# A change to a kernel

A Trainium2 kernel in Tile for eight cores. Each change is traced through the code before it is run; then its result is given, and at the end why.

## The inputs

From the reference program:

~~~python
kernel_name = 'mk_adaln_d1_jaxref_r8_e971c3'
~~~

The reference program's inputs, by name, type and shape, before any split over the cores:

~~~text
L0_attn_x: bfloat16 [1, 2048, 256]
L0_attn_w_qa: bfloat16 [256, 96]
L0_attn_q_a_norm_w: bfloat16 [96]
L0_attn_w_qb: bfloat16 [96, 3072]
L0_attn_w_kva: bfloat16 [256, 128]
L0_attn_kv_a_norm_w: bfloat16 [64]
L0_attn_w_kvb: bfloat16 [64, 4096]
L0_attn_w_o: bfloat16 [2048, 256]
L0_ffn_w_gate: bfloat16 [256, 8]
L0_ffn_wi_0: bfloat16 [8, 256, 128]
L0_ffn_wi_1: bfloat16 [8, 256, 128]
L0_ffn_wo: bfloat16 [8, 128, 256]
L0_c: bfloat16 [1, 256]
L0_wmod: bfloat16 [256, 1536]
~~~

## The kernel

This version passes the check below.

~~~python
import numpy as np
import ml_dtypes
import concourse.bass as bass
from concourse import mybir
BF = mybir.dt.bfloat16
F32 = mybir.dt.float32
ALU = mybir.AluOpType
ACTF = mybir.ActivationFunctionType
GROUPS = [list(range(8))]
S, D, H, NB = 2048, 256, 16, 16
QL, KL, DN, DR = 96, 64, 128, 64
SCALE = 1.0 / np.sqrt(192.0)
def input_shard_spec():
    ax = ("core_a", "core_b", "hbm")
    return {
        "L0_attn_w_qb": (None, ax),
        "L0_attn_w_kvb": (None, ax),
        "L0_attn_w_o": (ax, None),
    }
def _tables():
    inv = (1.0 / (10000.0 ** (np.arange(0, DR, 2, dtype=np.float32) / DR))).astype(np.float32)
    fr = np.outer(np.arange(S, dtype=np.float32), inv)
    emb = np.concatenate((fr, fr), -1)
    cos, sin = np.cos(emb), np.sin(emb)
    tok = np.concatenate((cos, sin), -1).reshape(2, 8, 8, 16, 128)
    tok = tok.transpose(2, 1, 3, 0, 4).reshape(8, 128, 2, 128)
    tra = np.stack((cos.T, sin.T), 1)
    con = np.zeros((128, 10, 128), np.float32)
    con[:, 0] = np.eye(128)
    con[:, 1] = np.triu(np.ones((128, 128)))
    for e in range(8):
        con[e, 2 + e, :] = 1.0
    b = ml_dtypes.bfloat16
    return tok.astype(b), tra.astype(b), con.astype(b)
def kernel(tc, ins, outs):
    nc = tc.nc
    out = outs[0][0]
    x = ins["L0_attn_x"][0]
    tok_np, tra_np, con_np = _tables()
    tok_d = nc.inline_tensor(tok_np, name="tok_tab")
    tra_d = nc.inline_tensor(tra_np, name="tra_tab")
    con_d = nc.inline_tensor(con_np, name="con_tab")
    with tc.sbuf_pool(name="w", bufs=1) as wp, tc.sbuf_pool(name="a", bufs=2) as ap_, \
            tc.psum_pool(name="ps", bufs=1) as pp:
        def wt(shape, dt=BF, name=None):
            return wp.tile(shape, dt, name=name)
        def mm_ps(shape, dt=F32):
            return pp.tile(shape, dt, name="mm", tag="mm", bufs=2)
        pid = nc.sync.partition_id()
        xv = x.rearrange("(b r p) d -> r b p d", r=8, p=16)
        idt = wt([128, 2, 128], name="idt")
        esel = wt([128, 8, 128], name="esel")
        xt = [wt([128, D], name=f"xt{j}") for j in range(2)]
        xo = [None, wt([64, D], name="xo2"), wt([64, D], name="xo3")]
        cs = wt([128, 2, 128], name="cs")
        cT = wt([128, 2], name="cT")
        wmA = wt([128, 2, 512], name="wmA")
        wmB = wt([128, 2, 1024], name="wmB")
        wcat = wt([128, 2, 288], name="wcat")
        wqb = wt([QL, 384], name="wqb")
        wkvb = wt([KL, 512], name="wkvb")
        wo_a = wt([128, 2, 256], name="wo_a")
        wqn_b = wt([QL, 1], name="wqn_b")
        wkn_b = wt([KL, 1], name="wkn_b")
        wqn = wt([QL, 1], F32, name="wqn")
        wkn = wt([128, 1], F32, name="wkn")
        tra = [wt([128, 2, 1024], name=f"tra{j}") for j in range(2)]
        wg = wt([128, 2, 8], name="wg")
        wi0 = [wt([128, 8, 128], name=f"wi0{k}") for k in range(2)]
        wi1 = [wt([128, 8, 128], name=f"wi1{k}") for k in range(2)]
        wo = wt([128, 8, 256], name="wo")
        wm = ins["L0_wmod"][:, :].rearrange("(k p) n -> p k n", p=128)
        nc.scalar.dma_start(out=cT[:], in_=ins["L0_c"][0].rearrange("(k p) -> p k", p=128))
        nc.scalar.dma_start(out=wmA[:], in_=wm[:, :, 0:512])
        nc.sync.dma_start(out=xt[0][:], in_=xv[bass.ds(pid, 1), 0:8])
        nc.sync.dma_start(out=idt[:], in_=con_d[:, 0:2, :])
        nc.sync.dma_start(out=wcat[:, :, 96:224], in_=ins["L0_attn_w_kva"][:, :].rearrange("(k p) n -> p k n", p=128))
        nc.sync.dma_start(out=wcat[:, :, 0:96], in_=ins["L0_attn_w_qa"][:, :].rearrange("(k p) n -> p k n", p=128))
        nc.sync.dma_start(out=cs[:], in_=tok_d[bass.ds(pid, 1)].rearrange("o p j d -> (o p) j d"))
        nc.sync.dma_start(out=xt[1][:], in_=xv[bass.ds(pid, 1), 8:16])
        nc.gpsimd.dma_start(out=wqn_b[:], in_=ins["L0_attn_q_a_norm_w"][:].rearrange("(p o) -> p o", o=1))
        nc.gpsimd.dma_start(out=wkn_b[:], in_=ins["L0_attn_kv_a_norm_w"][:].rearrange("(p o) -> p o", o=1))
        nc.sync.dma_start(out=wqb[:], in_=ins["L0_attn_w_qb"][:, :])
        nc.sync.dma_start(out=wkvb[:], in_=ins["L0_attn_w_kvb"][:, :])
        nc.sync.dma_start(out=tra[0][64:128], in_=tra_d[:, :, 0:1024])
        def after(dma, dep):
            tc.add_manual_dep(dma.ins, dep.ins.name,
                              mybir.DependencyInfo(mybir.DependencyClass.Sync, mybir.DependencyReason.DATA),
                              reason="bulk load after the gather's operands")
        def bulk1(dep):
            after(nc.sync.dma_start(out=wo_a[:], in_=ins["L0_attn_w_o"][:, :].rearrange("(h p) n -> p h n", p=128)), dep)
            after(nc.sync.dma_start(out=wmB[:], in_=wm[:, :, 512:1536]), dep)
        def bulk2(dep):
            after(nc.sync.dma_start(out=tra[1][64:128], in_=tra_d[:, :, 1024:2048]), dep)
            after(nc.sync.dma_start(out=wg[:], in_=ins["L0_ffn_w_gate"][:, :].rearrange("(k p) n -> p k n", p=128)), dep)
            after(nc.sync.dma_start(out=esel[:], in_=con_d[:, 2:10, :]), dep)
            for i in range(1, 3):
                after(nc.sync.dma_start(out=xo[i][:], in_=xv[bass.ds(pid, 1), 4 * i + 4:4 * i + 8]), dep)
            for k in range(2):
                after(nc.sync.dma_start(out=wi0[k][:], in_=ins["L0_ffn_wi_0"][:, 128 * k:128 * k + 128, :].rearrange("e p m -> p e m")), dep)
                after(nc.sync.dma_start(out=wi1[k][:], in_=ins["L0_ffn_wi_1"][:, 128 * k:128 * k + 128, :].rearrange("e p m -> p e m")), dep)
            after(nc.sync.dma_start(out=wo[:], in_=ins["L0_ffn_wo"][:, :, :].rearrange("e p n -> p e n")), dep)
        ident = idt[:, 0]
        tri = idt[:, 1]
        nhalf = wt([128, 4], F32, name="nhalf")
        nc.gpsimd.memset(nhalf[:], -0.5)
        th = wt([128, 2], F32, name="th")
        nc.scalar.activation(out=th[:], in_=cT[:], func=ACTF.Tanh, scale=0.5)
        sc2 = wt([128, 2], F32, name="sc2")
        nc.vector.scalar_tensor_tensor(out=sc2[:], in0=th[:], scalar=1.0, in1=cT[:], op0=ALU.add, op1=ALU.mult)
        sc = wt([128, 2], name="sc")
        nc.vector.tensor_scalar(out=sc[:], in0=sc2[:], scalar1=0.5, scalar2=None, op0=ALU.mult)
        mod = wt([128, 8], F32, name="mod")
        def modcols(wm_, col0, dst):
            ps = mm_ps([128, 4])
            for m in range(4):
                for k in range(2):
                    nc.tensor.matmul(ps[:, m:m + 1], wm_[:, k, col0 + 128 * m:col0 + 128 * m + 128], sc[:, k:k + 1],
                                     start=(k == 0), stop=(k == 1))
            nc.vector.tensor_copy(out=mod[:, dst:dst + 2], in_=ps[:, 0:2])
            nc.vector.tensor_scalar(out=mod[:, dst + 2:dst + 4], in0=ps[:, 2:4], scalar1=1.0, scalar2=None, op0=ALU.add)
        modcols(wmA, 0, 0)
        def rot_cols(dst, src, n):
            d = dst.rearrange("p k (i two) -> p k i two", two=2)
            s = src.rearrange("p k (i two) -> p k i two", two=2)
            nc.gpsimd.tensor_scalar(out=d[:, :, :, 0], in0=s[:, :, :, 1], scalar1=-1.0, scalar2=0.0, op0=ALU.mult, op1=ALU.add)
            nc.gpsimd.tensor_copy(out=d[:, :, :, 1], in_=s[:, :, :, 0])
        rot_cols(wcat[:, :, 224:288], wcat[:, :, 160:224], 64)
        def ln_stats(src, n, tag):
            st = ap_.tile([n, 6], F32, name="st" + tag)
            nc.vector.bn_stats(out=st[:], in_=src)
            mv = ap_.tile([n, 2], F32, name="mv" + tag)
            nc.vector.bn_aggr(out=mv[:], in_=st[:])
            ve = ap_.tile([n, 1], F32, name="ve" + tag)
            nc.vector.tensor_scalar(out=ve[:], in0=mv[:, 1:2], scalar1=1e-5, scalar2=None, op0=ALU.add)
            rs = ap_.tile([n, 1], F32, name="rs" + tag)
            nc.gpsimd.tensor_tensor(out=rs[:], in0=ve[:], in1=nhalf[0:n, 0:1], op=ALU.pow)
            return mv, rs
        def ln_apply(src, stats, mi, n, ps, tag):
            mv, rs = stats
            xn = ap_.tile([n, 256], BF, name="xn" + tag)
            nc.vector.tensor_scalar(out=xn[:], in0=src, scalar1=mv[:, 0:1], scalar2=rs[:], op0=ALU.subtract, op1=ALU.mult)
            hT = ap_.tile([128, 2, n], BF, name="hT" + tag)
            for k in range(2):
                nc.tensor.transpose(ps[:, k], xn[:, 128 * k:128 * k + 128], ident[0:n, 0:n])
            nc.vector.tensor_scalar(out=hT[:, 0], in0=ps[:, 0], scalar1=mod[:, mi + 2:mi + 3],
                                    scalar2=mod[:, mi:mi + 1], op0=ALU.mult, op1=ALU.add)
            nc.scalar.activation(out=hT[:, 1], in_=ps[:, 1], func=ACTF.Identity, scale=mod[:, mi + 3:mi + 4],
                                 bias=mod[:, mi + 1:mi + 2])
            return hT
        kq = [wt([128, 8, 256], name=f"kq{j}") for j in range(2)]
        va = [wt([128, 8, 72], name=f"va{j}") for j in range(2)]
        wvo_all = wt([128, 8, 256], name="wvo_all")
        nc.vector.memset(wkn[:], 1.0)
        nc.vector.tensor_copy(out=wkn[0:64], in_=wkn_b[:])
        nc.vector.tensor_copy(out=wqn[:], in_=wqn_b[:])
        mine = [wt([128, 256], name=f"mine{j}") for j in range(2)]
        kt = [wt([128, 128], name=f"kt{j}") for j in range(2)]
        kT = [wt([128, 4, 8, 16], name=f"kT{i}") for i in range(4)]
        wq = wt([96, 2, 128], name="wq")
        wr = wt([96, 2, 128], name="wr")
        def big(shape, dt=F32):
            return pp.tile(shape, dt, name="s", tag="s", bufs=2)
        def p1_a(j):
            return ln_stats(xt[j][:], 128, "p")
        def p1_b(j, stats):
            return ln_apply(xt[j][:], stats, 0, 128, mm_ps([128, 2, 128], BF), "p")
        def p1_c(j, hT):
            y = big([128, 288])
            for k in range(2):
                nc.tensor.matmul(y[:], hT[:, k], wcat[:, k], start=(k == 0), stop=(k == 1))
            ss = ap_.tile([128, 2], F32, name="ss")
            junk = ap_.tile([128, 96], F32, name="junk")
            nc.scalar.activation(out=junk[:], in_=y[:, 0:96], func=ACTF.Square, scale=float(96 ** -0.5), accum_out=ss[:, 0:1])
            nc.scalar.activation(out=junk[:, 0:64], in_=y[:, 96:160], func=ACTF.Square, scale=0.125, accum_out=ss[:, 1:2])
            kr = ap_.tile([128, 128], F32, name="kr")
            nc.vector.tensor_tensor(out=kr[:], in0=y[:, 160:288], in1=cs[:, j], op=ALU.mult)
            nc.vector.tensor_tensor(out=kt[j][:, 64:128], in0=kr[:, 0:64], in1=kr[:, 64:128], op=ALU.add)
            nc.vector.tensor_scalar(out=ss[:], in0=ss[:], scalar1=1e-6, scalar2=None, op0=ALU.add)
            rr = ap_.tile([128, 2], F32, name="rr")
            nc.gpsimd.tensor_tensor(out=rr[:], in0=ss[:], in1=nhalf[:, 0:2], op=ALU.pow)
            return y, rr
        def p1_d(j, y, rr):
            qn = ap_.tile([128, 96], BF, name="qn")
            nc.vector.tensor_scalar(out=kt[j][:, 0:64], in0=y[:, 96:160], scalar1=rr[:, 1:2], scalar2=None, op0=ALU.mult)
            nc.vector.tensor_scalar(out=qn[:], in0=y[:, 0:96], scalar1=rr[:, 0:1], scalar2=None, op0=ALU.mult)
            return qn
        def p1_e(j, qn):
            ps = big([128, 2, 128], BF)
            nc.tensor.transpose(ps[:, 0], kt[j][:], ident)
            nc.tensor.transpose(ps[0:96, 1], qn[:], ident)
            nc.vector.tensor_scalar(out=mine[j][:, 0:128], in0=ps[:, 0], scalar1=wkn[:], scalar2=None, op0=ALU.mult)
            return nc.scalar.activation(out=mine[j][0:96, 128:256], in_=ps[0:96, 1], func=ACTF.Copy, scale=wqn[:])
        def gather(j):
            with tc.collective(replica_groups=GROUPS, shared_outs=[kq[j][:], va[j][:]], sems=2) as cc:
                s0, s1 = cc.sems
                i0 = cc.remote_dma_broadcast_einops(kq[j][:], mine[j][:], remote_sem=s0, repeat="R p f -> S p R f")
                i1 = cc.remote_dma_broadcast_einops(va[j][:, :, 0:64], kt[j][:, 0:64], remote_sem=s1,
                                                    repeat="R (b p) l -> S (R p) b l", sizes=dict(p=16))
                cc.wait_inc(s0, i0, acquire=[kq[j][:]])
                cc.wait_inc(s1, i1, acquire=[va[j][:]])
        def kview(i):
            j, c = divmod(i, 2)
            return kq[j][:, :, 0:128].rearrange("q r (b p) -> q b r p", p=16)[:, 4 * c:4 * c + 4]
        def absorb_T():
            ps = mm_ps([128, 4, 128], BF)
            for h in range(2):
                nc.tensor.transpose(ps[:, h, 0:96], wqb[:, 192 * h:192 * h + 128], idt[0:96, 0, 0:96])
                nc.tensor.transpose(ps[:, 2 + h, 0:64], wkvb[:, 256 * h:256 * h + 128], idt[0:64, 0, 0:64])
                nc.tensor.transpose(ps[:, 2 + h, 64:128], wkvb[:, 256 * h + 128:256 * h + 256], idt[0:64, 0, 0:64])
            wT = wt([128, 4, 128], name="wT")
            nc.scalar.copy(out=wT[:, 0:2, 0:96], in_=ps[:, 0:2, 0:96])
            nc.scalar.copy(out=wT[:, 2:4], in_=ps[:, 2:4])
            return wT
        def absorb_mm():
            ps = mm_ps([128, 2, 64])
            for h in range(2):
                nc.tensor.matmul(ps[0:96, h], wT[:, h, 0:96], wT[:, 2 + h, 0:64], start=True, stop=True)
            nc.scalar.copy(out=wq[:, :, 0:64], in_=ps[0:96])
        wog = wt([128, 8, 256], name="wog")
        ga = wt([128, 256], F32, name="ga")
        gb = wt([128, 256], F32, name="gb")
        def late_weights():
            scb = wt([128, 2, 128], name="scb")
            for k in range(2):
                nc.vector.tensor_copy(out=scb[:, k], in_=sc[:, k:k + 1].broadcast_to([128, 128]))
            modcols(wmB, 256, 4)
            yield
            for col0, g, nm in ((0, ga, "ga"), (768, gb, "gb")):
                ps = mm_ps([128, 256])
                for k in range(2):
                    nc.tensor.matmul(ps[:], scb[:, k], wmB[:, k, col0:col0 + 256], start=(k == 0), stop=(k == 1))
                mg = wt([128, 256], F32, name=nm + "m")
                sg = wt([128, 256], F32, name=nm + "s")
                nc.vector.tensor_scalar(out=sg[:], in0=ps[:], scalar1=0.0, scalar2=2.0, op0=ALU.is_ge, op1=ALU.mult)
                nc.vector.tensor_scalar(out=sg[:], in0=sg[:], scalar1=-1.0, scalar2=None, op0=ALU.add)
                nc.vector.tensor_tensor(out=mg[:], in0=ps[:], in1=sg[:], op=ALU.mult)
                nc.vector.scalar_tensor_tensor(out=g[:], in0=mg[:], scalar=0.25, in1=sg[:], op0=ALU.max, op1=ALU.mult)
                yield
            ps = mm_ps([128, 256])
            for h in range(2):
                nc.tensor.matmul(ps[64 * h:64 * h + 64], wT[:, 2 + h, 64:128], wo_a[:, h], start=True, stop=True)
            wkn2 = wt([128, 1], F32, name="wkn2")
            wvo = wt([128, 256], name="wvo")
            nc.vector.tensor_copy(out=wkn2[0:64], in_=wkn_b[:])
            nc.vector.tensor_copy(out=wkn2[64:128], in_=wkn_b[:])
            nc.vector.scalar_tensor_tensor(out=wvo[:], in0=ps[:], scalar=wkn2[:], in1=ga[:], op0=ALU.mult, op1=ALU.mult)
            with tc.collective(replica_groups=GROUPS, shared_outs=[wvo_all[:]], sems=1) as cc:
                inc = cc.remote_dma_broadcast_einops(wvo_all[:], wvo[:], remote_sem=cc.sems[0], repeat="R p f -> S p R f")
                cc.wait_inc(cc.sems[0], inc, acquire=[wvo_all[:]])
            yield
            yield
            for e in range(8):
                nc.gpsimd.tensor_tensor(out=wog[:, e], in0=wo[:, e], in1=gb[:], op=ALU.mult)
        o_in = [wt([128, 8, 128], name="oin0"), wt([64, 8, 128], name="oin2"), wt([64, 8, 128], name="oin3")]
        qts = {}
        def qproj(i):
            j, c = divmod(i, 2)
            qa = kq[j][0:96, :, 128:256].rearrange("q r (b p) -> q b r p", p=16)[:, 4 * c:4 * c + 4]
            qt = ap_.tile([128, 2, 512], BF, name="qt")
            qts[i] = qt
            for h in range(2):
                p1 = mm_ps([128, 512])
                nc.tensor.matmul(p1[:], wq[:, h], qa, start=True, stop=True)
                p2 = mm_ps([128, 512])
                nc.tensor.matmul(p2[:], wr[:, h], qa, start=True, stop=True)
                nc.vector.tensor_tensor(out=qt[:, h], in0=p1[:], in1=tra[j][:, 0, 512 * c:512 * c + 512], op=ALU.mult)
                t2 = ap_.tile([128, 512], BF, name="t2")
                nc.vector.tensor_tensor(out=t2[64:128], in0=p2[64:128], in1=tra[j][64:128, 1, 512 * c:512 * c + 512], op=ALU.mult)
                nc.vector.tensor_tensor(out=qt[64:128, h], in0=qt[64:128, h], in1=t2[64:128], op=ALU.add)
                yield
        def attn(i):
            nkb = 4 * i + 4
            qt = qts[i]
            o = [pp.tile([128, 4, 65], F32, name=f"o{h}") for h in range(2)]
            ps_ = {}
            def av(kb):
                j, b = divmod(kb, 8)
                p = ps_.pop(kb)
                for h in range(2):
                    for sb in range(max(0, kb - 4 * i), 4):
                        nc.tensor.matmul(o[h][:, sb], p[:, h, 128 * sb:128 * sb + 128], va[j][:, b, 0:65],
                                         start=(kb == 0 and sb == 0), stop=(kb == 4 * i + sb), skip_group_check=True)
            for kb in range(nkb):
                q0 = 128 * max(0, kb - 4 * i)
                s = big([128, 2, 512])
                kTb = kT[kb // 4][:, kb % 4].rearrange("q r p -> q (r p)")
                for h in range(2):
                    nc.tensor.matmul(s[:, h, q0:512], kTb, qt[:, h, q0:512], start=True, stop=True)
                p = ap_.tile([128, 2, 512], BF, name="p", bufs=5)
                ps_[kb] = p
                nc.scalar.activation(out=p[:, :, q0:512], in_=s[:, :, q0:512], func=ACTF.Exp, scale=float(SCALE))
                if kb >= 4 * i:
                    for h in range(2):
                        nc.vector.tensor_tensor(out=p[:, h, q0:q0 + 128], in0=p[:, h, q0:q0 + 128], in1=tri, op=ALU.mult)
                yield
                if kb >= 2:
                    av(kb - 2)
            av(nkb - 2)
            av(nkb - 1)
            on = ap_.tile([128, 4, 128], BF, name="on")
            for h in range(2):
                rc = ap_.tile([128, 4, 1], F32, name="rc")
                nc.vector.reciprocal(out=rc[:], in_=o[h][:, :, 64:65])
                nc.vector.tensor_tensor(out=on[:, :, 64 * h:64 * h + 64], in0=o[h][:, :, 0:64],
                                        in1=rc[:].broadcast_to([128, 4, 64]), op=ALU.mult)
            dst = (o_in[0][0:64], o_in[0][64:128], o_in[1][:], o_in[2][:])[i]
            with tc.collective(replica_groups=GROUPS, shared_outs=[dst], sems=1) as cc:
                inc = cc.remote_dma_broadcast_einops(dst, on[:], remote_sem=cc.sems[0],
                                                     rearrange="R (S p) b l -> S (b p) R l", sizes=dict(p=16))
                cc.wait_inc(cc.sems[0], inc, acquire=[dst])
        def owner(w):
            n = (128, 64, 64)[w]
            nb = n // 16
            xs = xt[0] if w == 0 else xo[w]
            tag = f"o{w}"
            def psb(shape, dt=F32):
                return mm_ps(shape, dt) if w < 2 else big(shape, dt)
            oT = ap_.tile([128, 8, n], BF, name="oT" + tag, bufs=1)
            for g in range(2):
                ps = psb([128, 4, n], BF)
                for r in range(4):
                    nc.tensor.transpose(ps[:, r], o_in[w][:, 4 * g + r], ident[0:n, 0:n])
                if g == 0 or w < 2:
                    nc.vector.tensor_copy(out=oT[:, 4 * g:4 * g + 4], in_=ps[:])
                else:
                    nc.scalar.copy(out=oT[:, 4 * g:4 * g + 4], in_=ps[:])
            yield
            ps = psb([n, 256])
            for r in range(8):
                nc.tensor.matmul(ps[:], oT[:, r], wvo_all[:, r], start=(r == 0), stop=(r == 7))
            x1 = ap_.tile([n, 256], F32, name="x1" + tag, bufs=1)
            nc.vector.tensor_tensor(out=x1[:], in0=ps[:], in1=xs[:], op=ALU.add)
            stats = ln_stats(x1[:], n, tag)
            yield
            yield
            hT = ln_apply(x1[:], stats, 4, n, psb([128, 2, n], BF), tag)
            yield
            yield
            lg = psb([n, 8])
            for k in range(2):
                nc.tensor.matmul(lg[:], hT[:, k], wg[:, k], start=(k == 0), stop=(k == 1))
            ls = ap_.tile([n, 8], F32, name="ls" + tag)
            nc.vector.tensor_copy(out=ls[:], in_=lg[:])
            m8 = ap_.tile([n, 8], F32, name="m8" + tag)
            nc.vector.max(out=m8[:], in_=ls[:])
            ex = ap_.tile([n, 8], F32, name="ex" + tag)
            nc.vector.tensor_scalar(out=ex[:], in0=ls[:], scalar1=m8[:, 0:1], scalar2=None, op0=ALU.subtract)
            ee = ap_.tile([n, 8], F32, name="ee" + tag)
            nc.scalar.activation(out=ee[:], in_=ex[:], func=ACTF.Exp)
            aa, gT = [], None
            for g in range(2):
                h0 = psb([128, 4, n])
                h1 = psb([128, 4, n])
                for hh, ww in ((h0, wi0), (h1, wi1)):
                    for e in range(4):
                        for k in range(2):
                            nc.tensor.matmul(hh[:, e], ww[k][:, 4 * g + e], hT[:, k], start=(k == 0), stop=(k == 1))
                tt = ap_.tile([128, 4, n], BF, name="tt" + tag)
                nc.scalar.activation(out=tt[:], in_=h0[:], func=ACTF.Tanh, scale=0.5)
                aa_ = ap_.tile([128, 4, n], BF, name="aa" + tag)
                nc.vector.scalar_tensor_tensor(out=aa_[:], in0=tt[:], scalar=1.0, in1=h0[:], op0=ALU.add, op1=ALU.mult)
                bb_ = ap_.tile([128, 4, n], BF, name="bb" + tag)
                nc.vector.tensor_tensor(out=bb_[:], in0=aa_[:], in1=h1[:], op=ALU.mult)
                aa.append(bb_)
                if g == 0:
                    gg = ap_.tile([n, 8], F32, name="gg" + tag)
                    gs = ap_.tile([n, 1], F32, name="gs" + tag)
                    nc.vector.scalar_tensor_tensor(out=gg[:], in0=ls[:], scalar=m8[:, 1:2], in1=ee[:], op0=ALU.is_ge, op1=ALU.mult, accum_out=gs[:])
                    nc.vector.reciprocal(out=gs[:], in_=gs[:])
                    gn = ap_.tile([n, 8], BF, name="gn" + tag)
                    nc.vector.tensor_scalar(out=gn[:], in0=gg[:], scalar1=gs[:], scalar2=0.5, op0=ALU.mult, op1=ALU.mult)
                yield
                if n == 128:
                    yield
            gT = ap_.tile([8, n], BF, name="gT" + tag)
            ps = psb([8, n], BF)
            nc.tensor.transpose(ps[:], gn[:], ident[0:n, 0:n])
            nc.vector.tensor_copy(out=gT[:], in_=ps[:])
            yield
            it = ap_.tile([128, 8, n], BF, name="it" + tag, bufs=1)
            for g in range(2):
                G = psb([128, 4, n])
                for e in range(4):
                    nc.tensor.matmul(G[:, e], esel[0:8, 4 * g + e], gT[:], start=True, stop=True)
                nc.vector.tensor_tensor(out=it[:, 4 * g:4 * g + 4], in0=aa[g][:], in1=G[:], op=ALU.mult)
            yield
            ps = psb([n, 256])
            for e in range(8):
                nc.tensor.matmul(ps[:], it[:, e], wog[:, e], start=(e == 0), stop=(e == 7))
            ym = ap_.tile([n, 256], BF, name="ym" + tag, bufs=1)
            nc.vector.tensor_tensor(out=ym[:], in0=ps[:], in1=x1[:], op=ALU.add)
            ya = ap_.tile([128, nb, 256], BF, name="ya" + tag, bufs=1)
            with tc.collective(replica_groups=GROUPS, shared_outs=[ya[:]], sems=1) as cc:
                inc = cc.remote_dma_broadcast_einops(ya[:], ym[:], remote_sem=cc.sems[0],
                                                     repeat="R (b p) f -> S (R p) b f", sizes=dict(p=16))
                cc.wait_inc(cc.sems[0], inc, acquire=[ya[:]])
            r0 = (0, 1024, 1536)[w]
            nc.sync.dma_start(out=out[r0:r0 + 128 * nb].rearrange("(b q) d -> q b d", q=128), in_=ya[:])
        side = []
        def step():
            while side:
                try:
                    next(side[0])
                    return
                except StopIteration:
                    side.pop(0)
        def drive(main, start=0):
            for t, _ in enumerate(main):
                if t >= start:
                    step()
        def drain(g):
            for _ in g:
                pass
        ET = mybir.EngineType
        with tc.manual_schedule(engines={ET.PE, ET.Activation, ET.DVE, ET.Pool}):
            st0 = p1_a(0)
            for j in range(2):
                nc.gpsimd.memset(mine[j][96:128, 128:256], 0.0)
                nc.gpsimd.memset(va[j][:, :, 64:65], 1.0)
            nc.gpsimd.memset(tra[0][0:64, 0], 1.0)
            h0_ = p1_b(0, st0)
            st1 = p1_a(1)
            y0, rr0 = p1_c(0, h0_)
            nc.gpsimd.memset(wr[:], 0.0)
            h1_ = p1_b(1, st1)
            qn0 = p1_d(0, y0, rr0)
            p1_e(0, qn0)
            wT = absorb_T()
            y1, rr1 = p1_c(1, h1_)
            wqbr = wqb[:].rearrange("p (h n) -> p h n", h=2)[:, :, 128:192]
            gather(0)
            nc.gpsimd.tensor_copy(out=wq[:, :, 64:128], in_=wqbr)
            rot_cols(wr[:, :, 64:128], wqbr, 64)
            nc.gpsimd.memset(tra[1][0:64, 0], 1.0)
            absorb_mm()
            qn1 = p1_d(1, y1, rr1)
            e1 = p1_e(1, qn1)
            bulk1(e1)
            gather(1)
            nc.scalar.copy(out=kT[0][:], in_=kview(0))
            drain(qproj(0))
            nc.vector.tensor_copy(out=kT[1][:], in_=kview(1))
            bulk2(e1)
            q1 = qproj(1)
            side.append(q1)
            drive(attn(0))
            drain(q1)
            def kcopies():
                for i in (2, 3):
                    nc.vector.tensor_copy(out=kT[i][:], in_=kview(i))
                    yield
            q2, q3 = qproj(2), qproj(3)
            side.extend((q2, kcopies(), late_weights()))
            drive(attn(1), 1)
            drain(q2)
            side.append(q3)
            own0 = owner(0)
            side.append(own0)
            drive(attn(2))
            drain(q3)
            drive(attn(3))
            drain(own0)
            drain(owner(1))
            drain(owner(2))
~~~

## The check

Each version is built for the chip and then run in the instruction-level simulator with its race detector on. The run must end, and the outputs must be finite and agree with the reference within bounds. A version can fail by a data race, a semaphore race, a deadlock, NaN or inf, wrong values, a read of memory that it has not written, or a refusal by the build. The simulator fills memory that was never written with NaN and refuses most reads of bytes that still belong to an earlier tile. Tile gives a tile its slot at its first write; tiles of one tag take their slots in the order in which the code first writes them, while other ready work may be reordered; a deadlock over slots is found when the kernel is built.

## Change 1, to the kernel above

~~~diff
--- before.py
+++ after.py
@@ -24,7 +24,8 @@
     cos, sin = np.cos(emb), np.sin(emb)
     tok = np.concatenate((cos, sin), -1).reshape(2, 8, 8, 16, 128)
     tok = tok.transpose(2, 1, 3, 0, 4).reshape(8, 128, 2, 128)
-    tra = np.stack((cos.T, sin.T), 1)
+    tra = np.stack((cos.T, sin.T), 1).reshape(DR, 2, 4, 512).transpose(2, 0, 1, 3)
+    tra = np.concatenate((tra, tra), 1)
     con = np.zeros((128, 10, 128), np.float32)
     con[:, 0] = np.eye(128)
     con[:, 1] = np.triu(np.ones((128, 128)))
@@ -64,7 +65,7 @@
         wkn_b = wt([KL, 1], name="wkn_b")
         wqn = wt([QL, 1], F32, name="wqn")
         wkn = wt([128, 1], F32, name="wkn")
-        tra = [wt([128, 2, 1024], name=f"tra{j}") for j in range(2)]
+        tra = [wt([128, 2, 512], name=f"tra{j}") for j in range(4)]
         wg = wt([128, 2, 8], name="wg")
         wi0 = [wt([128, 8, 128], name=f"wi0{k}") for k in range(2)]
         wi1 = [wt([128, 8, 128], name=f"wi1{k}") for k in range(2)]
@@ -82,28 +83,33 @@
         nc.gpsimd.dma_start(out=wkn_b[:], in_=ins["L0_attn_kv_a_norm_w"][:].rearrange("(p o) -> p o", o=1))
         nc.sync.dma_start(out=wqb[:], in_=ins["L0_attn_w_qb"][:, :])
         nc.sync.dma_start(out=wkvb[:], in_=ins["L0_attn_w_kvb"][:, :])
-        nc.sync.dma_start(out=tra[0][64:128], in_=tra_d[:, :, 0:1024])
+        nc.sync.dma_start(out=tra[0][:], in_=tra_d[0])
         def after(dma, dep):
             tc.add_manual_dep(dma.ins, dep.ins.name,
                               mybir.DependencyInfo(mybir.DependencyClass.Sync, mybir.DependencyReason.DATA),
                               reason="bulk load after the gather's operands")
-        def bulk1(dep):
-            after(nc.sync.dma_start(out=wo_a[:], in_=ins["L0_attn_w_o"][:, :].rearrange("(h p) n -> p h n", p=128)), dep)
-            after(nc.sync.dma_start(out=wmB[:], in_=wm[:, :, 512:1536]), dep)
-        def bulk2(dep):
-            after(nc.sync.dma_start(out=tra[1][64:128], in_=tra_d[:, :, 1024:2048]), dep)
-            after(nc.sync.dma_start(out=wg[:], in_=ins["L0_ffn_w_gate"][:, :].rearrange("(k p) n -> p k n", p=128)), dep)
-            after(nc.sync.dma_start(out=esel[:], in_=con_d[:, 2:10, :]), dep)
-            for i in range(1, 3):
-                after(nc.sync.dma_start(out=xo[i][:], in_=xv[bass.ds(pid, 1), 4 * i + 4:4 * i + 8]), dep)
-            for k in range(2):
-                after(nc.sync.dma_start(out=wi0[k][:], in_=ins["L0_ffn_wi_0"][:, 128 * k:128 * k + 128, :].rearrange("e p m -> p e m")), dep)
-                after(nc.sync.dma_start(out=wi1[k][:], in_=ins["L0_ffn_wi_1"][:, 128 * k:128 * k + 128, :].rearrange("e p m -> p e m")), dep)
-            after(nc.sync.dma_start(out=wo[:], in_=ins["L0_ffn_wo"][:, :, :].rearrange("e p n -> p e n")), dep)
+        bulk = [
+            (wmB[:], wm[:, :, 512:1536]),
+            (wo_a[:], ins["L0_attn_w_o"][:, :].rearrange("(h p) n -> p h n", p=128)),
+            (tra[1][:], tra_d[1]),
+            (tra[2][:], tra_d[2]),
+            (wi0[0][:], ins["L0_ffn_wi_0"][:, 0:128, :].rearrange("e p m -> p e m")),
+            (wi0[1][:], ins["L0_ffn_wi_0"][:, 128:256, :].rearrange("e p m -> p e m")),
+            (wi1[0][:], ins["L0_ffn_wi_1"][:, 0:128, :].rearrange("e p m -> p e m")),
+            (wi1[1][:], ins["L0_ffn_wi_1"][:, 128:256, :].rearrange("e p m -> p e m")),
+            (wo[:], ins["L0_ffn_wo"][:, :, :].rearrange("e p n -> p e n")),
+            (wg[:], ins["L0_ffn_w_gate"][:, :].rearrange("(k p) n -> p k n", p=128)),
+            (esel[:], con_d[:, 2:10, :]),
+            (tra[3][:], tra_d[3]),
+            (xo[1][:], xv[bass.ds(pid, 1), 8:12]),
+            (xo[2][:], xv[bass.ds(pid, 1), 12:16]),
+        ]
+        def load_after(dep):
+            if bulk:
+                dst, src = bulk.pop(0)
+                after(nc.sync.dma_start(out=dst, in_=src), dep)
         ident = idt[:, 0]
         tri = idt[:, 1]
-        nhalf = wt([128, 4], F32, name="nhalf")
-        nc.gpsimd.memset(nhalf[:], -0.5)
         th = wt([128, 2], F32, name="th")
         nc.scalar.activation(out=th[:], in_=cT[:], func=ACTF.Tanh, scale=0.5)
         sc2 = wt([128, 2], F32, name="sc2")
@@ -131,10 +137,8 @@
             nc.vector.bn_stats(out=st[:], in_=src)
             mv = ap_.tile([n, 2], F32, name="mv" + tag)
             nc.vector.bn_aggr(out=mv[:], in_=st[:])
-            ve = ap_.tile([n, 1], F32, name="ve" + tag)
-            nc.vector.tensor_scalar(out=ve[:], in0=mv[:, 1:2], scalar1=1e-5, scalar2=None, op0=ALU.add)
             rs = ap_.tile([n, 1], F32, name="rs" + tag)
-            nc.gpsimd.tensor_tensor(out=rs[:], in0=ve[:], in1=nhalf[0:n, 0:1], op=ALU.pow)
+            nc.gpsimd.tensor_scalar(out=rs[:], in0=mv[:, 1:2], scalar1=1e-5, scalar2=-0.5, op0=ALU.add, op1=ALU.pow)
             return mv, rs
         def ln_apply(src, stats, mi, n, ps, tag):
             mv, rs = stats
@@ -154,11 +158,14 @@
         nc.vector.memset(wkn[:], 1.0)
         nc.vector.tensor_copy(out=wkn[0:64], in_=wkn_b[:])
         nc.vector.tensor_copy(out=wqn[:], in_=wqn_b[:])
+        ya = [wt([128, n, 256], name=f"ya{n}{k}") for k, n in enumerate((8, 4, 4))]
+        o_in = [wt([128, 8, 128], name="oin0"), wt([64, 8, 128], name="oin2"), wt([64, 8, 128], name="oin3")]
         mine = [wt([128, 256], name=f"mine{j}") for j in range(2)]
         kt = [wt([128, 128], name=f"kt{j}") for j in range(2)]
         kT = [wt([128, 4, 8, 16], name=f"kT{i}") for i in range(4)]
-        wq = wt([96, 2, 128], name="wq")
-        wr = wt([96, 2, 128], name="wr")
+        wn = wt([96, 128], name="wn")
+        wc = wt([96, 2, 64], name="wc")
+        wr = wt([96, 2, 64], name="wr")
         def big(shape, dt=F32):
             return pp.tile(shape, dt, name="s", tag="s", bufs=2)
         def p1_a(j):
@@ -176,9 +183,8 @@
             kr = ap_.tile([128, 128], F32, name="kr")
             nc.vector.tensor_tensor(out=kr[:], in0=y[:, 160:288], in1=cs[:, j], op=ALU.mult)
             nc.vector.tensor_tensor(out=kt[j][:, 64:128], in0=kr[:, 0:64], in1=kr[:, 64:128], op=ALU.add)
-            nc.vector.tensor_scalar(out=ss[:], in0=ss[:], scalar1=1e-6, scalar2=None, op0=ALU.add)
             rr = ap_.tile([128, 2], F32, name="rr")
-            nc.gpsimd.tensor_tensor(out=rr[:], in0=ss[:], in1=nhalf[:, 0:2], op=ALU.pow)
+            nc.gpsimd.tensor_scalar(out=rr[:], in0=ss[:], scalar1=1e-6, scalar2=-0.5, op0=ALU.add, op1=ALU.pow)
             return y, rr
         def p1_d(j, y, rr):
             qn = ap_.tile([128, 96], BF, name="qn")
@@ -191,14 +197,14 @@
             nc.tensor.transpose(ps[0:96, 1], qn[:], ident)
             nc.vector.tensor_scalar(out=mine[j][:, 0:128], in0=ps[:, 0], scalar1=wkn[:], scalar2=None, op0=ALU.mult)
             return nc.scalar.activation(out=mine[j][0:96, 128:256], in_=ps[0:96, 1], func=ACTF.Copy, scale=wqn[:])
+        cc, sems = None, []
+        def send(dst, src, **pat):
+            sem = sems.pop(0)
+            inc = cc.remote_dma_broadcast_einops(dst, src, remote_sem=sem, **pat)
+            cc.wait_inc(sem, inc, acquire=[dst])
         def gather(j):
-            with tc.collective(replica_groups=GROUPS, shared_outs=[kq[j][:], va[j][:]], sems=2) as cc:
-                s0, s1 = cc.sems
-                i0 = cc.remote_dma_broadcast_einops(kq[j][:], mine[j][:], remote_sem=s0, repeat="R p f -> S p R f")
-                i1 = cc.remote_dma_broadcast_einops(va[j][:, :, 0:64], kt[j][:, 0:64], remote_sem=s1,
-                                                    repeat="R (b p) l -> S (R p) b l", sizes=dict(p=16))
-                cc.wait_inc(s0, i0, acquire=[kq[j][:]])
-                cc.wait_inc(s1, i1, acquire=[va[j][:]])
+            send(kq[j][:], mine[j][:], repeat="R p f -> S p R f")
+            send(va[j][:, :, 0:64], kt[j][:, 0:64], repeat="R (b p) l -> S (R p) b l", sizes=dict(p=16))
         def kview(i):
             j, c = divmod(i, 2)
             return kq[j][:, :, 0:128].rearrange("q r (b p) -> q b r p", p=16)[:, 4 * c:4 * c + 4]
@@ -216,7 +222,7 @@
             ps = mm_ps([128, 2, 64])
             for h in range(2):
                 nc.tensor.matmul(ps[0:96, h], wT[:, h, 0:96], wT[:, 2 + h, 0:64], start=True, stop=True)
-            nc.scalar.copy(out=wq[:, :, 0:64], in_=ps[0:96])
+            nc.scalar.copy(out=wn[:], in_=ps[0:96].rearrange("p h n -> p (h n)"))
         wog = wt([128, 8, 256], name="wog")
         ga = wt([128, 256], F32, name="ga")
         gb = wt([128, 256], F32, name="gb")
@@ -245,30 +251,34 @@
             nc.vector.tensor_copy(out=wkn2[0:64], in_=wkn_b[:])
             nc.vector.tensor_copy(out=wkn2[64:128], in_=wkn_b[:])
             nc.vector.scalar_tensor_tensor(out=wvo[:], in0=ps[:], scalar=wkn2[:], in1=ga[:], op0=ALU.mult, op1=ALU.mult)
-            with tc.collective(replica_groups=GROUPS, shared_outs=[wvo_all[:]], sems=1) as cc:
-                inc = cc.remote_dma_broadcast_einops(wvo_all[:], wvo[:], remote_sem=cc.sems[0], repeat="R p f -> S p R f")
-                cc.wait_inc(cc.sems[0], inc, acquire=[wvo_all[:]])
+            send(wvo_all[:], wvo[:], repeat="R p f -> S p R f")
             yield
             yield
             for e in range(8):
                 nc.gpsimd.tensor_tensor(out=wog[:, e], in0=wo[:, e], in1=gb[:], op=ALU.mult)
-        o_in = [wt([128, 8, 128], name="oin0"), wt([64, 8, 128], name="oin2"), wt([64, 8, 128], name="oin3")]
         qts = {}
         def qproj(i):
             j, c = divmod(i, 2)
             qa = kq[j][0:96, :, 128:256].rearrange("q r (b p) -> q b r p", p=16)[:, 4 * c:4 * c + 4]
             qt = ap_.tile([128, 2, 512], BF, name="qt")
             qts[i] = qt
+            t = []
+            for k, w in enumerate((wc, wr)):
+                ps = mm_ps([128, 512])
+                nc.tensor.matmul(ps[:], w[:].rearrange("p h n -> p (h n)"), qa, start=True, stop=True)
+                t_ = ap_.tile([128, 512], BF, name=f"t{k}")
+                nc.vector.tensor_tensor(out=t_[:], in0=ps[:], in1=tra[i][:, k], op=ALU.mult)
+                t.append(t_)
+            pn = mm_ps([128, 512])
+            nc.tensor.matmul(pn[:], wn[:], qa, start=True, stop=True)
+            yield
             for h in range(2):
-                p1 = mm_ps([128, 512])
-                nc.tensor.matmul(p1[:], wq[:, h], qa, start=True, stop=True)
-                p2 = mm_ps([128, 512])
-                nc.tensor.matmul(p2[:], wr[:, h], qa, start=True, stop=True)
-                nc.vector.tensor_tensor(out=qt[:, h], in0=p1[:], in1=tra[j][:, 0, 512 * c:512 * c + 512], op=ALU.mult)
-                t2 = ap_.tile([128, 512], BF, name="t2")
-                nc.vector.tensor_tensor(out=t2[64:128], in0=p2[64:128], in1=tra[j][64:128, 1, 512 * c:512 * c + 512], op=ALU.mult)
-                nc.vector.tensor_tensor(out=qt[64:128, h], in0=qt[64:128, h], in1=t2[64:128], op=ALU.add)
-                yield
+                if i == 0:
+                    nc.scalar.copy(out=qt[0:64, h], in_=pn[64 * h:64 * h + 64])
+                else:
+                    nc.vector.tensor_copy(out=qt[0:64, h], in_=pn[64 * h:64 * h + 64])
+                nc.vector.tensor_tensor(out=qt[64:128, h], in0=t[0][64 * h:64 * h + 64], in1=t[1][64 * h:64 * h + 64], op=ALU.add)
+            yield
         def attn(i):
             nkb = 4 * i + 4
             qt = qts[i]
@@ -289,10 +299,13 @@
                     nc.tensor.matmul(s[:, h, q0:512], kTb, qt[:, h, q0:512], start=True, stop=True)
                 p = ap_.tile([128, 2, 512], BF, name="p", bufs=5)
                 ps_[kb] = p
-                nc.scalar.activation(out=p[:, :, q0:512], in_=s[:, :, q0:512], func=ACTF.Exp, scale=float(SCALE))
+                for h in ((0, 1), (slice(0, 2),))[i + kb > 0]:
+                    ex = nc.scalar.activation(out=p[:, h, q0:512], in_=s[:, h, q0:512], func=ACTF.Exp, scale=float(SCALE))
                 if kb >= 4 * i:
-                    for h in range(2):
-                        nc.vector.tensor_tensor(out=p[:, h, q0:q0 + 128], in0=p[:, h, q0:q0 + 128], in1=tri, op=ALU.mult)
+                    nc.vector.tensor_tensor(out=p[:, :, q0:q0 + 128], in0=p[:, :, q0:q0 + 128],
+                                            in1=idt[:, 1:2].broadcast_to([128, 2, 128]), op=ALU.mult)
+                if kb % 2 == 0 or i == 0:
+                    load_after(ex)
                 yield
                 if kb >= 2:
                     av(kb - 2)
@@ -305,10 +318,7 @@
                 nc.vector.tensor_tensor(out=on[:, :, 64 * h:64 * h + 64], in0=o[h][:, :, 0:64],
                                         in1=rc[:].broadcast_to([128, 4, 64]), op=ALU.mult)
             dst = (o_in[0][0:64], o_in[0][64:128], o_in[1][:], o_in[2][:])[i]
-            with tc.collective(replica_groups=GROUPS, shared_outs=[dst], sems=1) as cc:
-                inc = cc.remote_dma_broadcast_einops(dst, on[:], remote_sem=cc.sems[0],
-                                                     rearrange="R (S p) b l -> S (b p) R l", sizes=dict(p=16))
-                cc.wait_inc(cc.sems[0], inc, acquire=[dst])
+            send(dst, on[:], rearrange="R (S p) b l -> S (b p) R l", sizes=dict(p=16))
         def owner(w):
             n = (128, 64, 64)[w]
             nb = n // 16
@@ -390,13 +400,9 @@
                 nc.tensor.matmul(ps[:], it[:, e], wog[:, e], start=(e == 0), stop=(e == 7))
             ym = ap_.tile([n, 256], BF, name="ym" + tag, bufs=1)
             nc.vector.tensor_tensor(out=ym[:], in0=ps[:], in1=x1[:], op=ALU.add)
-            ya = ap_.tile([128, nb, 256], BF, name="ya" + tag, bufs=1)
-            with tc.collective(replica_groups=GROUPS, shared_outs=[ya[:]], sems=1) as cc:
-                inc = cc.remote_dma_broadcast_einops(ya[:], ym[:], remote_sem=cc.sems[0],
-                                                     repeat="R (b p) f -> S (R p) b f", sizes=dict(p=16))
-                cc.wait_inc(cc.sems[0], inc, acquire=[ya[:]])
+            send(ya[w][:], ym[:], repeat="R (b p) f -> S (R p) b f", sizes=dict(p=16))
             r0 = (0, 1024, 1536)[w]
-            nc.sync.dma_start(out=out[r0:r0 + 128 * nb].rearrange("(b q) d -> q b d", q=128), in_=ya[:])
+            nc.sync.dma_start(out=out[r0:r0 + 128 * nb].rearrange("(b q) d -> q b d", q=128), in_=ya[w][:])
         side = []
         def step():
             while side:
@@ -413,35 +419,33 @@
             for _ in g:
                 pass
         ET = mybir.EngineType
-        with tc.manual_schedule(engines={ET.PE, ET.Activation, ET.DVE, ET.Pool}):
+        shared = [t[:] for t in (*kq, *ya, *o_in, wvo_all)] + [t[:, :, 0:64] for t in va]
+        with tc.manual_schedule(engines={ET.PE, ET.Activation, ET.DVE, ET.Pool}), \
+                tc.collective(replica_groups=GROUPS, shared_outs=shared, sems=12) as cc:
+            sems = list(cc.sems)
             st0 = p1_a(0)
             for j in range(2):
                 nc.gpsimd.memset(mine[j][96:128, 128:256], 0.0)
                 nc.gpsimd.memset(va[j][:, :, 64:65], 1.0)
-            nc.gpsimd.memset(tra[0][0:64, 0], 1.0)
             h0_ = p1_b(0, st0)
             st1 = p1_a(1)
             y0, rr0 = p1_c(0, h0_)
-            nc.gpsimd.memset(wr[:], 0.0)
             h1_ = p1_b(1, st1)
             qn0 = p1_d(0, y0, rr0)
             p1_e(0, qn0)
+            gather(0)
             wT = absorb_T()
             y1, rr1 = p1_c(1, h1_)
             wqbr = wqb[:].rearrange("p (h n) -> p h n", h=2)[:, :, 128:192]
-            gather(0)
-            nc.gpsimd.tensor_copy(out=wq[:, :, 64:128], in_=wqbr)
-            rot_cols(wr[:, :, 64:128], wqbr, 64)
-            nc.gpsimd.memset(tra[1][0:64, 0], 1.0)
+            nc.gpsimd.tensor_copy(out=wc[:], in_=wqbr)
+            rot_cols(wr[:], wqbr, 64)
             absorb_mm()
             qn1 = p1_d(1, y1, rr1)
             e1 = p1_e(1, qn1)
-            bulk1(e1)
             gather(1)
             nc.scalar.copy(out=kT[0][:], in_=kview(0))
             drain(qproj(0))
             nc.vector.tensor_copy(out=kT[1][:], in_=kview(1))
-            bulk2(e1)
             q1 = qproj(1)
             side.append(q1)
             drive(attn(0))
~~~

### Trace

1. Hunks in order.
   - `_tables`: the array goes from [64,2,2048] to [4,64,2,512], then is doubled on axis 1 to [4,128,2,512].
   - `tra`: four tiles [128,2,512] instead of two [128,2,1024].
   - Loads: `tra[0]` up front. A `bulk` list of 14 entries is popped one at a time by `load_after`.
   - `nhalf` is removed; `rs` and `rr` come from a gpsimd `tensor_scalar` with add then pow.
   - `ya` and `o_in` are allocated early in pool `w`. `wq` is split into `wn` and `wc`; `wr` shrinks to [96,2,64].
   - One collective with 12 semaphores and a helper `send` replaces the separate collectives.
   - `qproj`: three matmuls into tag `mm`, new tiles `t0` and `t1`, two yields.
   - `attn`: the first exp is split by head, the mask is broadcast, `load_after(ex)` is added.
   - Main body: the memsets of `tra` and `wr` go, `gather(0)` moves up, `bulk1` and `bulk2` go.

2. Table shape. `tra_d[0]` is [128,2,512] and `tra[0][:]` is [128,2,512]. Row p holds column p mod 64 of `emb` and the column block holds positions 512i to 512i+511, with plane 0 cos and plane 1 sin. The matmul with `wc` gives head 0 on rows 0..63 and head 1 on rows 64..127, so the doubled rows match both heads.

3. Is any use of `nhalf` left? Both readers, in `ln_stats` and `p1_c`, are rewritten. The inputs `mv[:, 1:2]` and `ss[:]` are SBUF tiles, so GpSimd touches no PSUM. `ss` is filled by both `accum_out` columns before `rr` is formed. The arithmetic is (x+eps)^-0.5, as before.

4. Do 12 semaphores suffice? `gather` sends 2 each for j=0,1, giving 4; `wvo` 1; `attn` 4; `owner` 3. The total is 12, each popped once, so no two transfers share one. `with ... as cc` and `sems = list(cc.sems)` rebind the names in `kernel`'s own scope, which `send` reads by closure, so `None` is not seen at call time.

5. `gather(0)` moved up: it reads `mine[0]` and `kt[0]`. Rows 96..127 of `mine[0]` come from the memset, the rest from `p1_e(0, qn0)`, which stands just above. All bytes have a writer ahead of the read.

6. `qproj` operands. `pn` [128,512] fp32 is 2 KiB, one bank. `wn` is filled by `ps[0:96].rearrange(...)`, 128 columns, head-major. The copy from `pn[64:128]` to `qt[0:64]` has one PSUM input. The add takes `t[0]` and `t[1]` at the same start, 64h, so the two SBUF inputs share a quadrant; the Trainium skill's page on VectorE warns only where they differ. Three `mm` tiles pass through 2 slots: the third, `pn`, needs the slot of the first, whose reader is the multiply already issued. No cycle follows.

7. Who writes `tra[1]` before `qproj(1)` reads it? The list begins
   `(wmB[:], ...), (wo_a[:], ...), (tra[1][:], tra_d[1]), (tra[2][:], tra_d[2])`.
   The only writer is the `nc.sync.dma_start(out=dst, in_=src)` inside `load_after`. The old memset of `tra[1][0:64, 0]` and the old `bulk2(e1)` before `q1` are both gone.

8. Run `drive(attn(0))` by hand, with side = [q1] and start 0.
   - kb=0: exp for both heads, then `load_after(ex)` pops `wmB`. Then `yield`; t=0 satisfies `t >= start`, so `step()` runs `next(q1)`.
   - q1 runs from its top to its first `yield`. That stretch contains `nc.vector.tensor_tensor(out=t_[:], in0=ps[:], in1=tra[i][:, k], op=ALU.mult)` with i=1, for k=0 and k=1.
   - kb=1 pops `wo_a`; kb=2 pops `tra[1]`.
   The read of `tra[1]` is therefore issued two trips before the first write of that tile.

9. Could dependency tracking turn this round? Tile derives dependencies from the access history in code order, so the later DMA is at most a write after a read and would wait for the multiply. The DMA also carries `after(..., dep)` on the exp of kb=2. DVE is in the `manual_schedule` set, so its order is the written one. Nothing puts the load ahead of the read. `tra[1]` is in pool `w` with no earlier writer, so those bytes were never written.

10. Middle trips. `attn(0)` makes 4 pops, the last being `tra[2]`, ahead of q2 in `attn(1)`. `attn(1)` pops at kb=0,2,4,6 the four `wi` loads. Its 7 steps (start 1) spend two on q2, two on `kcopies`, and three on `late_weights` (modcols, ga, gb). `wmB` and `wo_a` are loaded by then.

11. `attn(2)`: t=0 does `wvo` and its send, t=1 the empty yield, t=2 the `wog` loop, then `StopIteration`, then q3's first stretch reading `tra[3]`. Pops so far: kb=0 `wo`, kb=2 `wg`. `esel` goes at kb=4 and `tra[3]` at kb=6. So `tra[3]` is also read before its write, while `wo` for `wog` is in time. All 14 entries are popped by the end of `attn(2)`, so `xo` precedes owners 1 and 2.

12. Weighing. Semaphores, shapes and operand legality close. The first fault met is the read of `tra[1]` in `qproj(1)`, which holds on every schedule; `tra[3]` repeats it later. The forecast is a read of unwritten memory. NaN flowing from that fill into `qt` is the secondary form, should the read itself not be reported first.

Verdict before the run: it reads memory that it has not written, or goes out of bounds (chance of passing: 3 in 100).

### Result

The version was refused by the build.

~~~text
AssertionError: tensor_scalar on nc.gpsimd: op0=add and op1=pow must each be one of bypass, add, subtract, mult, max, min, is_equal, is_gt, is_ge, is_le, is_lt, the Pool engine's TENSOR_SCALAR op set (neuron-cc: NCC_IXCG966 "Instruction engine check failed (Pool)"; a bit-vector op pair is a Vector-engine-only form there, NCC_IBIR766). not_equal and the bit-vector ops run on nc.vector.tensor_scalar; divide, pow, mod and abs_max on neither engine's tensor_scalar
~~~

## Trying a fix

The message refuses a `tensor_scalar` on `nc.gpsimd` with `op0=add` and `op1=pow`: `pow` is outside the Pool engine's TENSOR_SCALAR op set, and neither engine's `tensor_scalar` takes it. The change set this off by folding epsilon and power into one instruction, for `rs` in `ln_stats` and again for `rr` in `p1_c`. This repair supplies the power through a form already built, the GpSimd `tensor_tensor` with `nhalf`, so both sites and the tile return. The refusal hides steps 7, 8 and 11: `tra[1]` is popped at kb=2 while `q1` reads it after kb=0, and `tra[3]`, twelfth in `bulk`, is popped at kb=6 of `attn(2)` while `q3` reads it after kb=2. Reordering `bulk` cures both and keeps one load per pop.

~~~diff
--- before.py
+++ after.py
@@ -90,7 +90,7 @@
                               reason="bulk load after the gather's operands")
         bulk = [
+            (tra[1][:], tra_d[1]),
             (wmB[:], wm[:, :, 512:1536]),
             (wo_a[:], ins["L0_attn_w_o"][:, :].rearrange("(h p) n -> p h n", p=128)),
-            (tra[1][:], tra_d[1]),
             (tra[2][:], tra_d[2]),
             (wi0[0][:], ins["L0_ffn_wi_0"][:, 0:128, :].rearrange("e p m -> p e m")),
@@ -99,7 +99,7 @@
             (wi1[1][:], ins["L0_ffn_wi_1"][:, 128:256, :].rearrange("e p m -> p e m")),
             (wo[:], ins["L0_ffn_wo"][:, :, :].rearrange("e p n -> p e n")),
+            (tra[3][:], tra_d[3]),
             (wg[:], ins["L0_ffn_w_gate"][:, :].rearrange("(k p) n -> p k n", p=128)),
             (esel[:], con_d[:, 2:10, :]),
-            (tra[3][:], tra_d[3]),
             (xo[1][:], xv[bass.ds(pid, 1), 8:12]),
             (xo[2][:], xv[bass.ds(pid, 1), 12:16]),
@@ -111,4 +111,6 @@
         ident = idt[:, 0]
         tri = idt[:, 1]
+        nhalf = wt([128, 4], F32, name="nhalf")
+        nc.gpsimd.memset(nhalf[:], -0.5)
         th = wt([128, 2], F32, name="th")
         nc.scalar.activation(out=th[:], in_=cT[:], func=ACTF.Tanh, scale=0.5)
@@ -139,5 +141,7 @@
             nc.vector.bn_aggr(out=mv[:], in_=st[:])
             rs = ap_.tile([n, 1], F32, name="rs" + tag)
-            nc.gpsimd.tensor_scalar(out=rs[:], in0=mv[:, 1:2], scalar1=1e-5, scalar2=-0.5, op0=ALU.add, op1=ALU.pow)
+            ve = ap_.tile([n, 1], F32, name="ve" + tag)
+            nc.vector.tensor_scalar(out=ve[:], in0=mv[:, 1:2], scalar1=1e-5, scalar2=None, op0=ALU.add)
+            nc.gpsimd.tensor_tensor(out=rs[:], in0=ve[:], in1=nhalf[0:n, 0:1], op=ALU.pow)
             return mv, rs
         def ln_apply(src, stats, mi, n, ps, tag):
@@ -185,5 +189,6 @@
             nc.vector.tensor_tensor(out=kt[j][:, 64:128], in0=kr[:, 0:64], in1=kr[:, 64:128], op=ALU.add)
             rr = ap_.tile([128, 2], F32, name="rr")
-            nc.gpsimd.tensor_scalar(out=rr[:], in0=ss[:], scalar1=1e-6, scalar2=-0.5, op0=ALU.add, op1=ALU.pow)
+            nc.vector.tensor_scalar(out=ss[:], in0=ss[:], scalar1=1e-6, scalar2=None, op0=ALU.add)
+            nc.gpsimd.tensor_tensor(out=rr[:], in0=ss[:], in1=nhalf[:, 0:2], op=ALU.pow)
             return y, rr
         def p1_d(j, y, rr):
~~~

Both refused instructions are gone, and the restored form passed the build before. `tra[1]` is now popped at kb=0 of `attn(0)`, ahead of its yield, and `tra[3]` at kb=2 of `attn(2)`, ahead of the step that starts `q3`. `wg` moves to kb=4 and `esel` to kb=6, still before `owner(0)` reads them. `nhalf` costs 32 bytes a partition. What remains is the untested single collective with 12 semaphores; the rest looks closed. Chance of passing: 77 in 100.

The patched version passed the check.

The run confirms that the patched version builds and passes; it was not run on a chip. The patch cures the refusal and keeps the rest of the change, apart from the order of `bulk`. It gives up the fused add and power, so the add is again its own VectorE instruction ahead of GpSimd's power. The add alone could likely stay in the Pool `tensor_scalar`. The new order of `bulk` was not tested alone, so its need rests on the code.

## Why change 1 failed

The deciding rule is that Pool's `tensor_scalar` accepts only its own set of ops; `pow` is not in it, and VectorE's `tensor_scalar` does not take `pow` either. It comes from the build's message. Before the change, these lines were protected by taking the power in a different Pool instruction, with a constant tile as second input. The place of the epsilon add did not matter, since `add` is in the Pool set.

On a chip. The build refuses this version, so no program exists and nothing reaches a chip.

The trace in hindsight. Step 3 went wrong. Step 1 had noted the new form as "a gpsimd `tensor_scalar` with add then pow"; step 3 checked the memory of the inputs and the algebra, and closed. It never asked whether an operation accepted in Pool's `tensor_tensor` is also accepted in Pool's `tensor_scalar`. The removed lines gave the clue: they built a constant tile only to raise to -0.5, while the only Pool `tensor_scalar` in the kernel before the change, in `rot_cols`, used `mult` and `add`. The exact list is in the message.

Steps 7 to 9 and 11 follow from the code, though no run showed that fault: the build stopped first, and the patched version no longer has it. Ranking it first was the error in step 12. Step 12 is also false where it says that "operand legality" closes: no step checked the ops of the Pool `tensor_scalar` against that engine. Step 5 is loose on one point: the memset fills only columns 128..255 of rows 96..127 of `mine[0]`, and columns 0..127 of those rows come from `p1_e`; its conclusion stands.

To carry over. When an edit moves an operation into another instruction, fused or alone, check each op against what that instruction accepts on that engine; that `pow` is accepted in Pool's `tensor_tensor` does not carry over to its `tensor_scalar`.
